# Relation-id constant set-up: Pool iota writes, the Vector follow-up, and their use in the edge-coefficient one-hots

A Trainium2 kernel in raw Bass, reviewed for correctness before it was run.

## The reference

~~~python
import numpy as np
import jax
import jax.numpy as jnp
def _softmax(x, axis=-1):
    return jax.nn.softmax(x, axis=axis)
def _gelu(x):
    return jax.nn.gelu(x, approximate=True)
def _silu(x):
    return jax.nn.silu(x)
def _sigmoid(x):
    return jax.nn.sigmoid(x)
def _layernorm(x, axis=-1, eps=1e-05):
    m = jnp.mean(x, axis=axis, keepdims=True)
    v = jnp.var(x, axis=axis, keepdims=True)
    return (x - m) / jnp.sqrt(v + eps)
def _scatter_add(tgt, idx, src, axis=0):
    return tgt.at[idx].add(src)
def _segment_sum(src, seg, n):
    return jax.ops.segment_sum(src, seg, n)
kernel_name = 'mk_gnn_resnorm_d2_gnn_r32_7c126a'
def setup_inputs(seed: int=0):
    np.random.seed(seed)
    _w = jnp.asarray
    def _rec_inputs():
        import jax
        import jax.numpy as jnp
        _gk = jax.random.key(seed)
        x = -0.000202 + 1 * jax.random.normal(jax.random.fold_in(_gk, 1), (3125, 128), jnp.float32)
        _s = jax.random.randint(jax.random.fold_in(_gk, 2), (25000,), 0, 3125, jnp.int32)
        _d = jax.random.randint(jax.random.fold_in(_gk, 3), (25000,), 0, 3125, jnp.int32)
        _loop = jnp.arange(3125, dtype=jnp.int32)
        src = jnp.concatenate([_s, _d, _loop])
        dst = jnp.concatenate([_d, _s, _loop])
        _o = jnp.argsort(dst, stable=True)
        src = src[_o]
        dst = dst[_o]
        edge_type_32 = jax.random.randint(jax.random.fold_in(_gk, 13), (53125,), 0, 32, jnp.int32)
        edge_weight1 = jax.random.uniform(jax.random.fold_in(_gk, 14), (53125, 1), jnp.float32, 0.0, 0.999998)
        return (x, src, dst, edge_type_32, edge_weight1)
    x, src, dst, edge_type_32, edge_weight1 = _rec_inputs()
    def _L0_gnn_setup():
        import jax, jax.numpy as jnp
        import numpy as np
        N_NODES = 50000
        N_EDGES = 25000
        IN_DIM = 128
        HID_DIM = 128
        BN_EPS = 1e-05
        key = jax.random.key(seed)
        ks = jax.random.split(key, 7)
        x = jax.random.normal(ks[0], (N_NODES, IN_DIM), dtype=jnp.float32)
        edge_index = jax.random.randint(ks[1], (2, N_EDGES), 0, N_NODES, dtype=jnp.int32)
        edge_attr = jax.random.uniform(ks[2], (N_EDGES, 1), dtype=jnp.float32)
        W = jax.random.normal(ks[3], (IN_DIM, HID_DIM), dtype=jnp.float32) / np.sqrt(IN_DIM)
        b = jnp.zeros((HID_DIM,), dtype=jnp.float32)
        gamma = jnp.ones((HID_DIM,), dtype=jnp.float32)
        beta = jnp.zeros((HID_DIM,), dtype=jnp.float32)
        return {'x': x, 'edge_index': edge_index, 'edge_attr': edge_attr, 'W': W, 'b': b, 'gamma': gamma, 'beta': beta}
    _L0_gnn_all = _L0_gnn_setup()
    _L0_gnn_in = {k: v for k, v in _L0_gnn_all.items() if k in ('W', 'b', 'gamma', 'beta')}
    del _L0_gnn_all
    def _L1_gnn_setup():
        import jax, jax.numpy as jnp
        import numpy as np
        N_NODES = 50000
        N_EDGES = 15625
        IN_FEAT = 128
        OUT_FEAT = 128
        NUM_RELS = 32
        NUM_BASES = 8
        key = jax.random.key(seed)
        ks = jax.random.split(key, 8)
        h = jax.random.normal(ks[0], (N_NODES, IN_FEAT), dtype=jnp.float32)
        src = jax.random.randint(ks[1], (N_EDGES,), 0, N_NODES, dtype=jnp.int32)
        dst = jax.random.randint(ks[2], (N_EDGES,), 0, N_NODES, dtype=jnp.int32)
        etype = jax.random.randint(ks[3], (N_EDGES,), 0, NUM_RELS, dtype=jnp.int32)
        norm = jax.random.uniform(ks[4], (N_EDGES, 1), dtype=jnp.float32)
        weight = jax.random.normal(ks[5], (NUM_BASES, IN_FEAT, OUT_FEAT), dtype=jnp.float32) * 0.05
        w_comp = jax.random.normal(ks[6], (NUM_RELS, NUM_BASES), dtype=jnp.float32) * 0.3
        bias_param = jax.random.normal(ks[7], (OUT_FEAT,), dtype=jnp.float32) * 0.05
        return {'h': h, 'src': src, 'dst': dst, 'etype': etype, 'norm': norm, 'weight': weight, 'w_comp': w_comp, 'bias_param': bias_param}
    _L1_gnn_all = _L1_gnn_setup()
    _L1_gnn_in = {k: v for k, v in _L1_gnn_all.items() if k in ('weight', 'w_comp', 'bias_param')}
    del _L1_gnn_all
    return {'x': x, 'src': src, 'dst': dst, 'edge_type_32': edge_type_32, 'edge_weight1': edge_weight1, 'L0_gnn_W': _L0_gnn_in['W'], 'L0_gnn_b': _L0_gnn_in['b'], 'L0_gnn_gamma': _L0_gnn_in['gamma'], 'L0_gnn_beta': _L0_gnn_in['beta'], 'L1_gnn_weight': _L1_gnn_in['weight'], 'L1_gnn_w_comp': _L1_gnn_in['w_comp'], 'L1_gnn_bias_param': _L1_gnn_in['bias_param']}
def reference(x, src, dst, edge_type_32, edge_weight1, L0_gnn_W, L0_gnn_b, L0_gnn_gamma, L0_gnn_beta, L1_gnn_weight, L1_gnn_w_comp, L1_gnn_bias_param):
    import jax
    import jax.numpy as jnp
    def _L0_gnn_ref(x, edge_index, edge_attr, W, b, gamma, beta):
        import jax, jax.numpy as jnp
        import numpy as np
        N_NODES = 50000
        N_EDGES = 25000
        IN_DIM = 128
        HID_DIM = 128
        BN_EPS = 1e-05
        n = x.shape[0]
        loop = jnp.arange(n, dtype=edge_index.dtype)
        src = jnp.concatenate([edge_index[0], loop])
        dst = jnp.concatenate([edge_index[1], loop])
        deg = jax.ops.segment_sum(jnp.ones_like(dst, dtype=x.dtype), dst, num_segments=n)
        dinv = jnp.where(deg > 0, jax.lax.rsqrt(deg), 0.0)
        norm = dinv[src] * dinv[dst]
        h = x @ W
        msg = h[src] * norm[:, None]
        agg = jax.ops.segment_sum(msg, dst, num_segments=n) + b
        y = jax.nn.relu(agg)
        mean = jnp.mean(y, axis=0)
        var = jnp.var(y, axis=0)
        return gamma * (y - mean) * jax.lax.rsqrt(var + BN_EPS) + beta
    def _L1_gnn_ref(h, src, dst, etype, norm, weight, w_comp, bias_param):
        import jax, jax.numpy as jnp
        import numpy as np
        N_NODES = 50000
        N_EDGES = 15625
        IN_FEAT = 128
        OUT_FEAT = 128
        NUM_RELS = 32
        NUM_BASES = 8
        hsrc = h[src]
        coef = w_comp[etype]
        msg = jnp.zeros((hsrc.shape[0], weight.shape[2]), dtype=h.dtype)
        for b in range(weight.shape[0]):
            msg = msg + hsrc @ weight[b] * coef[:, b][:, None]
        msg = msg * norm
        node_repr = jax.ops.segment_sum(msg, dst, num_segments=h.shape[0])
        node_repr = node_repr + bias_param
        return jax.nn.relu(node_repr)
    edge_index = jnp.stack([src, dst])
    x = _layernorm(x + _L0_gnn_ref(x, edge_index, edge_weight1, L0_gnn_W, L0_gnn_b, L0_gnn_gamma, L0_gnn_beta), axis=-1)
    x = _layernorm(x + _L1_gnn_ref(x, src, dst, edge_type_32, edge_weight1, L1_gnn_weight, L1_gnn_w_comp, L1_gnn_bias_param), axis=-1)
    return x
_drawn_inputs = setup_inputs
def setup_inputs(seed=0):
    import zlib
    import numpy as np
    out = dict(_drawn_inputs(seed))
    spreads = {'L0_gnn_b': (0.0, 0.1), 'L0_gnn_gamma': (1.0, 0.2), 'L0_gnn_beta': (0.0, 0.1)}
    factors = {}
    for name, (base, spread) in spreads.items():
        noise = np.random.default_rng([zlib.crc32(name.encode()), seed]).standard_normal(out[name].shape)
        drawn = base * np.exp(spread * noise) if base else spread * noise
        out[name] = jnp.asarray(drawn.astype(out[name].dtype))
    for name, factor in factors.items():
        out[name] = (out[name] * factor).astype(out[name].dtype)
    return out
~~~

## The kernel before

This version failed with a data race:

~~~text
RaceCondition: Serialization hazard (Pool instruction with Q7 core 2 writing SBUF partitions 32-47 then Pool instruction with Q7 core 0 writing SBUF partitions 32-47): the earlier instruction is Pool instruction #20 and engine Pool is only synchronized with Pool instructions through #13 when the current instruction issues; two Q7 cores both reading, or both writing, the same 16 SBUF partitions at the same time can corrupt data and hang the Pool engine (seen on trn2 hardware). Make the Pool engine wait for the earlier instruction's completion before it issues the current one.
Earlier instruction:
I-175 :  PL Iota out=[dt.float32@iota_win_set:[[12, 128], [1, 12]]] pattern=[[1, 12]] base=0 channel_multiplier=0 
Current instruction:
I-178 :  PL Iota out=[dt.float32@rel_id_set+32:[[1, 32], [1, 1]]] pattern=[[0, 1]] base=0 channel_multiplier=1 
~~~

~~~python
from contextlib import ExitStack
import concourse.bass as bass
import numpy as np
from concourse import mybir
F32 = mybir.dt.float32
BF16 = mybir.dt.bfloat16
FP16 = mybir.dt.float16
I32 = mybir.dt.int32
ALU = mybir.AluOpType
ACT = mybir.ActivationFunctionType
AX_X = mybir.AxisListType.X
P = 128
EPS = 1e-5
def gnn_kernel(nc, x, src, dst, etype, eweight, w0, b0, gamma, beta, w1, wcomp, b1, out, x1_dram):
    N, D = x.shape
    E = src.shape[0]
    K = w1.shape[0]
    R = wcomp.shape[0]
    assert D == P
    TILES = -(-E // P)
    UNIT = 32
    TILES = -(-TILES // UNIT) * UNIT
    HB = -(-N // P)
    NTAIL = N - (HB - 1) * P
    NPAD = HB * P
    WIN = 12
    LAST_BASE = NPAD - WIN
    PASSES = -(-N // WIN) + 1
    KEYS = HB * WIN
    BATCH = 16
    NB = TILES // BATCH
    BW = BATCH * WIN
    TG = -(-TILES // P)
    TLAST = TILES - (TG - 1) * P
    FULL_ROWS = E // P - (TG - 1) * P
    REST = E % P
    HALF = 8
    RING = 2 * HALF
    GROUPS = P // R
    GT = TILES // GROUPS
    CT = 13
    CHUNKS = GT // CT
    assert GT % CT == 0 and CT * GROUPS * K <= 512 and TLAST == 32 and 0 < REST
    with ExitStack() as ctx:
        def sb(name, shape, dt):
            return ctx.enter_context(nc.sbuf_tensor(name, shape, dt))
        def ps(name, shape, dt=F32):
            return ctx.enter_context(nc.psum_tensor(name, shape, dt))
        def sem(name):
            return ctx.enter_context(nc.semaphore(name))
        ident = sb("ident", [P, P], F32)
        ones = sb("ones", [P, P], F32)
        iota_row = sb("iota_row", [P, P], FP16)
        iota_keys = sb("iota_keys", [P, KEYS], FP16)
        iota_blk = sb("iota_blk", [P, HB], F32)
        iota_win = sb("iota_win", [P, WIN], F32)
        win_ends = sb("win_ends", [1, PASSES], F32)
        rel_id = sb("rel_id", [P, 1], F32)
        X = sb("X", [P, HB, D], F32)
        W0 = sb("W0", [P, D], F32)
        W1 = sb("W1", [P, K, D], F32)
        b0_all = sb("b0_all", [P, D], F32)
        gamma_all = sb("gamma_all", [P, D], F32)
        beta_all = sb("beta_all", [P, D], F32)
        b1_all = sb("b1_all", [P, D], F32)
        wblk = sb("wblk", [P, GROUPS, K], F32)
        ew_t = sb("ew_t", [P, TG, P], F32)
        base_t = sb("base_t", [P, TG], F32)
        max_t = sb("max_t", [P, TG], F32)
        rel = sb("rel", [P, TILES], F32)
        relw = sb("relw", [P, TILES], F32)
        ew = sb("ew", [P, TILES], F32)
        src_i = sb("src_i", [P, TILES], I32)
        ohw = sb("ohw", [P, TILES, WIN], BF16)
        zeros = sb("zeros", [P, P], BF16)
        base_row0 = sb("base_row0", [1, TG * P], F32)
        coef = sb("coef", [P, TILES, K], F32)
        base_row = sb("base_row", [1, TG * P], F32)
        span_row = sb("span_row", [1, TG * P], F32)
        base_i = sb("base_i", [1, TG * P], I32)
        span_max = sb("span_max", [1, 1], F32)
        npass_f = sb("npass_f", [1, 1], F32)
        npass_i = sb("npass_i", [1, 1], I32)
        dinv = sb("dinv", [P, HB], F32)
        Xs = sb("Xs", [P, HB, D], F32)
        OHS = 2 * BATCH
        stage0 = sb("stage0", [P, 2, 2, BATCH], F32)
        sums_all = sb("sums", [P, K * NPAD], F32)
        sums = sums_all[:, :].rearrange("p (k n) -> p k n", k=K)
        sum0 = sums_all[:, 0:NPAD]
        def inside(at, dt, *dims, space=sums_all, size=K * NPAD):
            words = -(-int(np.prod(dims)) * (4 if dt in (F32, I32) else 2) // 4)
            assert at + words <= size
            names = "abcd"[:len(dims)]
            view = space[:, at:at + words].bitcast(dt).rearrange(
                f"p ({' '.join(names)}) -> p {' '.join(names)}", **dict(zip(names, dims)))
            return view, at + words
        at = NPAD
        Xp = []
        for _ in range(3):
            part, at = inside(at, BF16, HB, D)
            Xp.append(part)
        counts, at = inside(at, BF16, 2, HB, BW)
        types, at = inside(at, I32, CT * P)
        oh_type, at = inside(at, F32, CT * P)
        dst_ti, at = inside(at, I32, TG, P)
        src_ti, at = inside(at, I32, TG, P)
        dst_t, at = inside(at, F32, TG, P)
        src_t, at = inside(at, F32, TG, P)
        rel_t, at = inside(at, F32, TG, P)
        hist_at = at
        oh_src, at = inside(at, BF16, OHS, P)
        oh_key, at = inside(at, BF16, OHS, KEYS)
        hist_lo, at = inside(hist_at, BF16, 16, P)
        oh_blk, at = inside(at, BF16, TILES, HB)
        idx = sb("idx", [P, 2, HALF], I32)
        ring_words = RING * D + RING * K * WIN
        rings = sb("rings", [P, ring_words], F32)
        G, at = inside(0, F32, RING, D, space=rings, size=ring_words)
        S, at = inside(at, F32, RING, K, WIN, space=rings, size=ring_words)
        keylo, at = inside(0, F32, 2, TILES, space=rings, size=ring_words)
        src_hi, at = inside(at, F32, TILES, space=rings, size=ring_words)
        valid, at = inside(at, F32, TILES, space=rings, size=ring_words)
        int_a, at = inside(at, I32, TILES, space=rings, size=ring_words)
        dst_lo, at = inside(at, F32, TILES, space=rings, size=ring_words)
        dst_hi, at = inside(at, F32, TILES, space=rings, size=ring_words)
        stats = sb("stats", [P, HB, 6], F32)
        mv = sb("mv", [P, HB, 2], F32)
        rstd = sb("rstd", [P, HB], F32)
        bn_a = sb("bn_a", [P, D], F32)
        bn_b = sb("bn_b", [P, D], F32)
        eps_c = sb("eps_c", [P, 1], F32)
        Y = sb("Y", [P, HB, D], F32)
        ring_ps = [ps(f"ring_ps{i}", [P, 512]) for i in range(4)]
        z_ps = [ps(f"z_ps{i}", [P, 512]) for i in range(2)]
        misc = [ps(f"misc{i}", [P, 512]) for i in range(2)]
        s_iota = sem("s_iota")
        s_const = sem("s_const")
        s_pad = sem("s_pad")
        s_ldst = sem("s_ldst")
        s_lsrc = sem("s_lsrc")
        s_lew = sem("s_lew")
        s_lx = sem("s_lx")
        s_lw = sem("s_lw")
        s_types = sem("s_types")
        s_dve = sem("s_dve")
        s_tr = sem("s_tr")
        s_tab = sem("s_tab")
        s_prep = sem("s_prep")
        s_hist = sem("s_hist")
        s_histmm = sem("s_histmm")
        s_oht = sem("s_oht")
        s_cmm = sem("s_cmm")
        s_cev = sem("s_cev")
        s_deg = sem("s_deg")
        s_act = sem("s_act")
        s_xs = sem("s_xs")
        s_xT = sem("s_xT")
        s_xTc = sem("s_xTc")
        s_key = sem("s_key")
        s_stage0 = sem("s_stage0")
        s_oh = sem("s_oh")
        s_cnt_mm = sem("s_cnt_mm")
        s_cnt = sem("s_cnt")
        s_z = sem("s_z")
        s_zadd = sem("s_zadd")
        s_zself = sem("s_zself")
        s_turn = sem("s_turn")
        s_y = sem("s_y")
        s_yev = sem("s_yev")
        s_bn = sem("s_bn")
        s_x1 = sem("s_x1")
        s_x1st = sem("s_x1st")
        s_stage1 = sem("s_stage1")
        s_g = [sem(f"s_g{i}") for i in range(RING)]
        s_S = sem("s_S")
        s_mm = sem("s_mm")
        s_add = sem("s_add")
        s_fin = sem("s_fin")
        s_fev = sem("s_fev")
        s_outr = sem("s_outr")
        s_out = sem("s_out")
        s_ohw = sem("s_ohw")
        s_zero = sem("s_zero")
        def passes(eng):
            eng.wait_ge(s_prep, 1)
            return eng.value_load(npass_i[0:1, 0:1], min_val=1, max_val=PASSES)
        def block_rows(h):
            return P if h < HB - 1 else NTAIL
        def edges_by_tile(a):
            full = (TG - 1) * P * P
            return (a[0:full].rearrange("(g t p) -> t g p", t=P, p=P),
                    a[full:full + FULL_ROWS * P].rearrange("(t p) -> t p", p=P),
                    a[full + FULL_ROWS * P:E].rearrange("(t p) -> t p", t=1))
        block = ctx.enter_context(nc.Block())
        @block.sync
        def _(sp):
            def load_edges(tile, a, signal):
                main, rows, rest = edges_by_tile(a)
                sp.dma_start(tile[:, 0:TG - 1, :], main).then_inc(signal, 16)
                sp.dma_start(tile[0:FULL_ROWS, TG - 1, :], rows).then_inc(signal, 16)
                sp.dma_start(tile[FULL_ROWS:FULL_ROWS + 1, TG - 1, 0:REST], rest).then_inc(signal, 16)
            sp.wait_ge(s_pad, 1)
            load_edges(dst_ti, dst, s_ldst)
            load_edges(src_ti, src, s_lsrc)
            load_edges(ew_t, eweight.rearrange("e o -> (e o)"), s_lew)
            for c in range(CHUNKS):
                if c == 0:
                    sp.wait_ge(s_pad, 2)
                else:
                    sp.wait_ge(s_oht, c)
                for g in range(GROUPS):
                    e0 = (g * GT + c * CT) * P
                    n = min(CT * P, E - e0)
                    sp.dma_start(types[g * R:(g + 1) * R, 0:n],
                                 etype[e0:e0 + n].partition_broadcast(R)).then_inc(s_types, 16)
            sp.wait_ge(s_x1, 1)
            sp.dma_start(x1_dram[0:(HB - 1) * P, :].rearrange("(h p) f -> p h f", p=P),
                         Xs[:, 0:HB - 1, :]).then_inc(s_x1st, 16)
            sp.dma_start(x1_dram[(HB - 1) * P:N, :], Xs[0:NTAIL, HB - 1, :]).then_inc(s_x1st, 16)
            for h in range(HB):
                sp.wait_ge(s_outr, h + 1)
                n = block_rows(h)
                sp.dma_start(out[h * P:h * P + n, :], Y[0:n, h, :]).then_inc(s_out, 16)
            sp.wait_ge(s_out, 16 * HB)
        @block.gpsimd
        def _(pool):
            g = nc.gpsimd
            g.memset(dst_ti[:, TG - 1, :], -1)
            g.memset(src_ti[:, TG - 1, :], 0)
            g.memset(ew_t[:, TG - 1, :], 0.0).then_inc(s_pad, 1)
            g.memset(types[:, :], 0).then_inc(s_pad, 1)
            g.memset(X[:, HB - 1, :], 0.0)
            g.memset(wblk[:, :, :], 0.0).then_inc(s_pad, 1)
            g.memset(ones[:, :], 1.0)
            g.memset(zeros[:, :], 0.0)
            g.memset(ident[:, :], 0.0).then_inc(s_iota, 1)
            pool.wait_ge(s_iota, 1)
            g.affine_select(out=ident[:, :], in_=ident[:, :], compare_op=ALU.not_equal, fill=1.0, base=0,
                            pattern=[[-1, P]], channel_multiplier=1)
            g.memset(eps_c[:, :], EPS)
            imprecise = dict(allow_small_or_imprecise_dtypes=True)
            g.iota(iota_row[:, :], [[1, P]], base=0, channel_multiplier=0, **imprecise)
            g.iota(iota_keys[:, :], [[1, KEYS]], base=1, channel_multiplier=0, **imprecise)
            g.iota(iota_blk[:, :], [[1, HB]], base=0, channel_multiplier=0, **imprecise)
            g.iota(iota_win[:, :], [[1, WIN]], base=0, channel_multiplier=0, **imprecise)
            g.iota(win_ends[:, :], [[WIN, PASSES]], base=WIN, channel_multiplier=0, **imprecise)
            for r in range(GROUPS):
                last = g.iota(rel_id[r * R:(r + 1) * R, :], [[0, 1]], base=0, channel_multiplier=1, **imprecise)
            last.then_inc(s_const, 1)
            n_pass = passes(pool)
            with pool.Fori(0, n_pass) as w:
                pool.wait_ge(s_key, w + 1)
                pool.sem_inc(s_turn)
                with pool.Fori(0, NB // 2) as i:
                    for b in range(2):
                        m = w * NB + i * 2 + b
                        pool.wait_ge(s_oh, (m + 1) * BATCH)
                        g.tensor_copy(stage0[:, b, :, :],
                                      keylo[:, :, bass.ds((i * 2 + b) * BATCH, BATCH)]).then_inc(s_stage0, 1)
            pool.wait_ge(s_zself, n_pass * TILES + 1)
            pool.sem_inc(s_turn)
            g.memset(sums_all[:, NPAD:], 0.0)
            pool.wait_ge(s_y, HB)
            g.memset(sum0, 0.0).then_inc(s_zero, 1)
            pool.wait_ge(s_x1st, 32)
            with pool.Fori(0, n_pass) as w:
                with pool.Fori(0, TILES // RING) as i:
                    for b in range(2):
                        pool.wait_ge(s_stage1, w * (TILES // HALF) + i * 2 + b + 1)
                        pool.sem_inc(s_turn)
                        for j in range(HALF):
                            q = b * HALF + j
                            g.indirect_dma_start(G[:, q, :], None, x1_dram[:, :],
                                                 bass.IndirectOffsetOnAxis(ap=idx[:, b, j:j + 1], axis=0)
                                                 ).then_inc(s_g[q], 16)
        @block.scalar
        def _(act):
            a = nc.scalar
            act.dma_start(X[:, 0:HB - 1, :],
                          x[0:(HB - 1) * P, :].rearrange("(h p) f -> p h f", p=P)).then_inc(s_lx, 16)
            act.dma_start(W0[:, :], w0).then_inc(s_lw, 16)
            act.dma_start(W1[:, :, :], w1.rearrange("k f o -> f k o")).then_inc(s_lw, 16)
            for vec, tile in ((b0, b0_all), (gamma, gamma_all), (beta, beta_all), (b1, b1_all)):
                act.dma_start(tile[:, :], vec.partition_broadcast(P)).then_inc(s_lw, 16)
            act.wait_ge(s_pad, 3)
            act.dma_start(X[0:NTAIL, HB - 1, :], x[(HB - 1) * P:N, :]).then_inc(s_lx, 16)
            for g in range(GROUPS):
                act.dma_start(wblk[g * R:(g + 1) * R, g, :], wcomp).then_inc(s_lw, 16)
            act.wait_ge(s_histmm, TILES + 16)
            a.activation(dinv[:, :], misc[1][:, 0:HB], ACT.Sqrt, bias=ones[:, 0:1]).then_inc(s_deg, 1)
            act.wait_ge(s_xs, 1)
            a.copy(Xp[0][:, :, :], Xs[:, :, :]).then_inc(s_act, 1)
            act.wait_ge(s_xs, 2)
            a.copy(Xp[1][:, :, :], Y[:, :, :]).then_inc(s_act, 1)
            for q in range(-(-HB // 4)):
                n = min(4, HB - 4 * q)
                act.wait_ge(s_xT, q + 1)
                a.copy(sum0[:, 4 * q * P:(4 * q + n) * P], z_ps[q % 2][:, 0:n * P]).then_inc(s_xTc, 1)
            act.sem_inc(s_cnt, 4)
            n_pass = passes(act)
            with act.Fori(0, n_pass) as w:
                with act.Fori(0, NB // 2) as i:
                    for b in range(2):
                        m = w * NB + i * 2 + b
                        act.wait_ge(s_z, m + 1)
                        for j in range(BATCH):
                            act.wait_ge(s_cnt_mm, m * BATCH + (OHS + j + 1))
                            a.copy(counts[:, b, :, j * WIN:(j + 1) * WIN],
                                   ring_ps[j % 4][:, 0:KEYS].rearrange("p (h j) -> p h j", j=WIN)
                                   ).then_inc(s_cnt, 1)
            for q in range(-(-HB // 4)):
                n = min(4, HB - 4 * q)
                act.wait_ge(s_yev, 4 * q + n)
                a.activation(Y[:, 4 * q:4 * q + n, :], Y[:, 4 * q:4 * q + n, :], ACT.Relu).then_inc(s_act, 1)
            n_act = 2 + -(-HB // 4)
            act.wait_ge(s_bn, 1)
            a.activation(Xs[:, :, :], Y[:, :, :], ACT.Square).then_inc(s_act, 1)
            act.wait_ge(s_bn, 2)
            a.activation(bn_b[:, :], misc[1][:, 0:D], ACT.Sqrt, bias=eps_c[:, :], scale=1.0 / N).then_inc(s_act, 1)
            act.wait_ge(s_bn, 3)
            a.activation(rstd[:, :], mv[:, :, 1], ACT.Sqrt, bias=eps_c[:, :]).then_inc(s_act, 1)
            with act.Fori(0, n_pass) as w:
                with act.Fori(0, TILES // RING) as i:
                    for b in range(2):
                        t0 = i * RING + b * HALF
                        act.wait_ge(s_mm, w * TILES + t0 + HALF)
                        a.copy(idx[:, b, :], src_i[:, bass.ds(t0, HALF)]).then_inc(s_stage1, 1)
            for h in range(HB):
                act.wait_ge(s_fev, h + 1)
                a.activation(rstd[:, h:h + 1], mv[:, h, 1:2], ACT.Sqrt, bias=eps_c[:, :]).then_inc(s_act, 1)
        @block.tensor
        def _(pe):
            t = nc.tensor
            pe.wait_ge(s_const, 1)
            pe.wait_ge(s_tab, 1)
            for k, col in ((0, base_t), (1, max_t)):
                for g in range(TG):
                    last = t.matmul(misc[k][0:1, g * P:(g + 1) * P], col[:, g:g + 1], ident[:, :],
                                    start=True, stop=True)
            last.then_inc(s_tr, 1)
            pe.wait_ge(s_lew, 48)
            for k, by_tile in enumerate((rel_t, src_t, dst_t, ew_t)):
                for g in range(TG):
                    n = P if g < TG - 1 else TLAST
                    last = t.transpose(ring_ps[k][:, g * P:g * P + n], by_tile[0:n, g, :], ident[0:n, 0:n])
                last.then_inc(s_tr, 1)
            pe.wait_ge(s_tab, 2)
            t.matmul(misc[1][:, 0:HB], zeros[:, :], zeros[:, 0:HB], start=True, stop=False,
                     skip_group_check=True)
            pe.sem_inc(s_histmm, 16)
            with pe.Fori(0, TILES // 16) as i:
                for j in range(16):
                    pe.wait_ge(s_hist, i * 16 + (16 + j + 1))
                    t.matmul(misc[1][:, 0:HB], hist_lo[:, j, :], oh_blk[:, bass.ds(i * 16 + j, 1), :],
                             start=False, stop=False, skip_group_check=True).then_inc(s_histmm, 1)
            pe.wait_ge(s_lw, 16 * (6 + GROUPS))
            for c in range(CHUNKS):
                pe.wait_ge(s_oht, c + 1)
                if c >= 1:
                    pe.wait_ge(s_cev, c)
                for j in range(CT):
                    last = t.matmul(misc[0][:, j * GROUPS * K:(j + 1) * GROUPS * K],
                                    oh_type[:, j * P:(j + 1) * P], wblk[:, :, :].rearrange("p g k -> p (g k)"),
                                    start=True, stop=True)
                last.then_inc(s_cmm, 1)
            pe.wait_ge(s_xs, 1)
            for q in range(-(-HB // 4)):
                if q >= 2:
                    pe.wait_ge(s_xTc, q - 1)
                for j in range(min(4, HB - 4 * q)):
                    last = t.transpose(z_ps[q % 2][:, j * P:(j + 1) * P], Xs[:, 4 * q + j, :], ident[:, :])
                last.then_inc(s_xT, 1)
            pe.wait_ge(s_xTc, -(-HB // 4))
            pe.sem_inc(s_cnt_mm, OHS)
            pe.sem_inc(s_z, 2)
            pe.sem_inc(s_mm, RING)
            def count(m, b, js=range(BATCH)):
                for j in js:
                    pe.wait_ge(s_oh, m * BATCH + (OHS + j + 1))
                    pe.wait_ge(s_cnt, m * BATCH + (j + 1))
                    t.matmul(ring_ps[j % 4][:, 0:KEYS], oh_src[:, b * BATCH + j, :],
                             oh_key[:, b * BATCH + j, :], start=True, stop=True).then_inc(s_cnt_mm, 1)
            def aggregate(m, b):
                pe.wait_ge(s_cnt, m * BATCH + (4 + BATCH))
                pe.wait_ge(s_zadd, m + 1)
                for h in range(HB):
                    for k in range(3):
                        last = t.matmul(z_ps[b][:, 0:BW], Xp[k][:, h, :], counts[:, b, h, :],
                                        start=(h == 0 and k == 0), stop=(h == HB - 1 and k == 2))
                last.then_inc(s_z, 1)
            n_pass = passes(pe)
            pe.wait_ge(s_act, 2)
            pe.wait_ge(s_xs, 3)
            with pe.Fori(0, n_pass) as w:
                count(w * NB, 0)
                with pe.Fori(0, NB // 2 - 1) as i:
                    m = w * NB + i * 2
                    count(m + 1, 1)
                    aggregate(m, 0)
                    count(m + 2, 0)
                    aggregate(m + 1, 1)
                m = w * NB + (NB - 2)
                count(m + 1, 1)
                aggregate(m, 0)
                aggregate(m + 1, 1)
            pe.wait_ge(s_zself, n_pass * TILES + 1)
            for h in range(HB):
                if h >= 4:
                    pe.wait_ge(s_yev, h - 3)
                t.matmul(ring_ps[h % 4][:, 0:D], sum0[:, h * P:(h + 1) * P], W0[:, :],
                         start=True, stop=True).then_inc(s_y, 1)
            for k in range(2):
                vals = Y if k == 0 else Xs
                if k == 1:
                    pe.wait_ge(s_act, 2 + -(-HB // 4) + 1)
                for h in range(HB):
                    if k == 0:
                        pe.wait_ge(s_act, 2 + h // 4 + 1)
                    n = block_rows(h)
                    last = t.matmul(misc[k][:, 0:D], ones[0:n, :], vals[0:n, h, :], start=(h == 0), stop=(h == HB - 1))
                last.then_inc(s_y, 1)
            with pe.Fori(0, n_pass) as w:
                with pe.Fori(0, TILES // RING) as i:
                    for j in range(RING):
                        done = w * TILES + i * RING + (j + 1)
                        if j % HALF == 0:
                            pe.wait_ge(s_S, (w * (TILES // RING) + i) * 2 + (j // HALF + 1))
                        pe.wait_ge(s_add, done)
                        pe.wait_ge(s_g[j], (w * (TILES // RING) + i) * 16 + 16)
                        t.matmul(ring_ps[j % 4][:, 0:K * WIN], G[:, j, :],
                                 S[:, j, :, :].rearrange("p k j -> p (k j)"),
                                 start=True, stop=True).then_inc(s_mm, 1)
            pe.wait_ge(s_add, n_pass * TILES + 4)
            for h in range(HB):
                if h >= 4:
                    pe.wait_ge(s_fin, h - 3)
                for k in range(K):
                    last = t.matmul(ring_ps[h % 4][:, 0:D], sums[:, k, h * P:(h + 1) * P], W1[:, k, :],
                                    start=(k == 0), stop=(k == K - 1))
                last.then_inc(s_y, 1)
        @block.vector
        def _(dve):
            v = nc.vector
            chain = [0]
            def done(ins):
                chain[0] += 1
                ins.then_inc(s_dve, 1)
                dve.wait_ge(s_dve, chain[0])
            dve.wait_ge(s_const, 1)
            dve.wait_ge(s_ldst, 48)
            done(v.tensor_copy(dst_t[:, :, :], dst_ti[:, :, :]))
            done(v.tensor_scalar(rel_t[:, :, :], dst_t[:, :, :], 0.0, 8192.0, ALU.is_lt, ALU.mult))
            done(v.tensor_tensor(rel_t[:, :, :], rel_t[:, :, :], dst_t[:, :, :], ALU.add))
            v.tensor_reduce(max_t[:, :], dst_t[:, :, :], AX_X, ALU.max)
            done(v.tensor_reduce(base_t[:, :], rel_t[:, :, :], AX_X, ALU.min))
            done(v.tensor_scalar(base_t[:, :], base_t[:, :], float(LAST_BASE), None, ALU.min))
            for g in range(TG):
                last = v.tensor_scalar(rel_t[:, g, :], dst_t[:, g, :], base_t[:, g:g + 1], None, ALU.subtract)
            dve.wait_ge(s_lsrc, 48)
            last = v.tensor_copy(src_t[:, :, :], src_ti[:, :, :])
            last.then_inc(s_tab, 1)
            dve.wait_ge(s_tr, 1)
            v.tensor_copy(base_i[:, :], misc[0][0:1, :])
            v.tensor_copy(base_row0[:, :], misc[0][0:1, :])
            done(v.tensor_copy(base_row[:, :], misc[0][0:1, :]))
            done(v.tensor_tensor(span_row[:, :], misc[1][0:1, :], base_row[:, :], ALU.subtract))
            done(v.tensor_reduce(span_max[:, :], span_row[:, :], AX_X, ALU.max))
            done(v.tensor_scalar(win_ends[:, :], win_ends[:, :], span_max[:, :], None, ALU.is_le))
            done(v.tensor_reduce(npass_f[:, :], win_ends[:, :], AX_X, ALU.add))
            done(v.tensor_scalar(npass_f[:, :], npass_f[:, :], 1.0, None, ALU.add))
            v.tensor_copy(npass_i[:, :], npass_f[:, :]).then_inc(s_prep, 1)
            dve.wait_ge(s_tr, 4)
            cols = slice(0, TILES)
            v.tensor_copy(relw[:, :], ring_ps[0][:, cols])
            v.tensor_copy(rel[:, :], ring_ps[0][:, cols])
            v.tensor_copy(src_i[:, :], ring_ps[1][:, cols])
            done(v.tensor_copy(int_a[:, :], ring_ps[2][:, cols]))
            done(v.tensor_scalar(src_hi[:, :].bitcast(I32), int_a[:, :], 7, 31, ALU.logical_shift_right, ALU.bitwise_and))
            v.tensor_copy(dst_hi[:, :], src_hi[:, :].bitcast(I32))
            done(v.tensor_scalar(int_a[:, :], int_a[:, :], 127, None, ALU.bitwise_and))
            v.tensor_copy(dst_lo[:, :], int_a[:, :])
            done(v.tensor_scalar(int_a[:, :], src_i[:, :], 127, None, ALU.bitwise_and))
            v.tensor_copy(keylo[:, 1, :], int_a[:, :])
            done(v.tensor_scalar(int_a[:, :], src_i[:, :], 7, None, ALU.logical_shift_right))
            v.tensor_copy(src_hi[:, :], int_a[:, :])
            dve.wait_ge(s_tr, 5)
            done(v.tensor_copy(ew[:, :], ring_ps[3][:, cols]))
            done(v.tensor_tensor(oh_blk[:, :, :], iota_blk[:, :].unsqueeze(1).to_broadcast([P, TILES, HB]),
                                 dst_hi[:, :].unsqueeze(2).to_broadcast([P, TILES, HB]), ALU.is_equal)
                 )
            dve.sem_inc(s_tab, 1)
            dve.sem_inc(s_hist, 16)
            with dve.Fori(0, TILES // 16) as i:
                for j in range(16):
                    if j == 0:
                        dve.wait_ge(s_histmm, i * 16 + 16)
                    v.tensor_scalar(hist_lo[:, j, :], iota_row[:, :], dst_lo[:, bass.ds(i * 16 + j, 1)], None,
                                    ALU.is_equal).then_inc(s_hist, 1)
            for c in range(CHUNKS):
                dve.wait_ge(s_types, 16 * GROUPS * (c + 1))
                if c >= 1:
                    dve.wait_ge(s_cmm, c)
                v.tensor_scalar(oh_type[:, :], types[:, :], rel_id[:, :], None, ALU.is_equal).then_inc(s_oht, 1)
                dve.wait_ge(s_cmm, c + 1)
                for g in range(GROUPS):
                    t0 = g * GT + c * CT
                    last = v.tensor_tensor(
                        coef[:, t0:t0 + CT, :],
                        misc[0][:, 0:CT * GROUPS * K].rearrange("p (j g k) -> p j g k", g=GROUPS, k=K)[:, :, g, :],
                        ew[:, t0:t0 + CT].unsqueeze(2).to_broadcast([P, CT, K]), ALU.mult)
                last.then_inc(s_cev, 1)
            dve.wait_ge(s_deg, 1)
            done(v.reciprocal(dinv[:, :], dinv[:, :]))
            dve.wait_ge(s_lx, 32)
            v.tensor_tensor(Xs[:, :, :], X[:, :, :], dinv[:, :].unsqueeze(2).to_broadcast([P, HB, D]),
                            ALU.mult).then_inc(s_xs, 1)
            dve.wait_ge(s_act, 1)
            v.tensor_tensor(Y[:, :, :], Xs[:, :, :], Xp[0][:, :, :], ALU.subtract).then_inc(s_xs, 1)
            dve.wait_ge(s_act, 2)
            v.tensor_tensor(Xp[2][:, :, :], Y[:, :, :], Xp[1][:, :, :], ALU.subtract).then_inc(s_xs, 1)
            n_pass = passes(dve)
            def next_windows():
                v.tensor_scalar(relw[:, :], relw[:, :], float(-WIN), None, ALU.add).then_inc(s_ohw, 1)
                v.tensor_scalar(base_row[:, :], base_row[:, :], float(WIN), float(LAST_BASE),
                                ALU.add, ALU.min).then_inc(s_ohw, 1)
            def first_windows():
                done(v.tensor_copy(relw[:, :], rel[:, :]))
                done(v.tensor_copy(base_row[:, :], base_row0[:, :]))
            def one_hots(m, b):
                dve.wait_ge(s_stage0, m + 1)
                dve.wait_ge(s_cnt_mm, (m + 1) * BATCH)
                for j in range(BATCH):
                    q = b * BATCH + j
                    v.tensor_scalar(oh_src[:, q, :], iota_row[:, :], stage0[:, b, 1, j:j + 1], None, ALU.is_equal)
                    v.tensor_scalar(oh_key[:, q, :], iota_keys[:, :], stage0[:, b, 0, j:j + 1], None,
                                    ALU.is_equal).then_inc(s_oh, 1)
            def add_batch(w, i, b):
                m = w * NB + i * 2 + b
                for j in range(BATCH):
                    tile = (i * 2 + b) * BATCH + j
                    at = v.value_load(base_i[0:1, bass.ds(tile, 1)], min_val=0, max_val=LAST_BASE)
                    if j == 0:
                        dve.wait_ge(s_z, m + 3)
                    dve.wait_ge(s_zself, w * TILES + tile + 1)
                    ins = v.tensor_tensor(sum0[:, bass.ds(at, WIN)], sum0[:, bass.ds(at, WIN)],
                                          z_ps[b][:, j * WIN:(j + 1) * WIN], ALU.add)
                    ins.then_inc(s_zself, 1)
                dve.wait_ge(s_zself, w * TILES + (tile + 2))
                dve.sem_inc(s_zadd, 1)
            dve.sem_inc(s_zadd, 2)
            dve.sem_inc(s_zself, 1)
            dve.sem_inc(s_oh, OHS)
            dve.wait_ge(s_xTc, -(-HB // 4))
            with dve.Fori(0, n_pass) as w:
                v.tensor_scalar(valid[:, :], relw[:, :], 0.0, None, ALU.is_ge).then_inc(s_ohw, 1)
                v.scalar_tensor_tensor(keylo[:, 0, :], src_hi[:, :], float(WIN), relw[:, :], ALU.mult,
                                       ALU.add).then_inc(s_ohw, 1)
                dve.wait_ge(s_ohw, w * 6 + 2)
                v.scalar_tensor_tensor(valid[:, :], relw[:, :], float(WIN - 1), valid[:, :], ALU.is_le,
                                       ALU.mult).then_inc(s_ohw, 1)
                dve.wait_ge(s_ohw, w * 6 + 3)
                v.scalar_tensor_tensor(keylo[:, 0, :], keylo[:, 0, :], 1.0, valid[:, :], ALU.add,
                                       ALU.mult).then_inc(s_key, 1)
                one_hots(w * NB, 0)
                one_hots(w * NB + 1, 1)
                with dve.Fori(0, NB // 2 - 1) as i:
                    one_hots(w * NB + i * 2 + 2, 0)
                    add_batch(w, i, 0)
                    one_hots(w * NB + i * 2 + 3, 1)
                    add_batch(w, i, 1)
                add_batch(w, NB // 2 - 1, 0)
                add_batch(w, NB // 2 - 1, 1)
                next_windows()
                dve.wait_ge(s_ohw, w * 6 + 5)
                v.tensor_copy(base_i[:, :], base_row[:, :]).then_inc(s_ohw, 1)
                dve.wait_ge(s_ohw, w * 6 + 6)
                dve.sem_inc(s_turn)
            dve.wait_ge(s_lw, 16 * (6 + GROUPS))
            for h in range(HB):
                dve.wait_ge(s_y, h + 1)
                v.scalar_tensor_tensor(Y[:, h, :], ring_ps[h % 4][:, 0:D], dinv[:, h:h + 1], b0_all[:, :],
                                       ALU.mult, ALU.add).then_inc(s_yev, 1)
            dve.wait_ge(s_y, HB + 1)
            done(v.tensor_scalar(bn_a[:, :], misc[0][:, 0:D], 1.0 / N, None, ALU.mult))
            v.tensor_tensor(Y[:, :, :], Y[:, :, :], bn_a[:, :].unsqueeze(1).to_broadcast([P, HB, D]),
                            ALU.subtract).then_inc(s_bn, 1)
            v.tensor_tensor(X[:, :, :], X[:, :, :], beta_all[:, :].unsqueeze(1).to_broadcast([P, HB, D]), ALU.add)
            dve.wait_ge(s_y, HB + 2)
            dve.sem_inc(s_bn, 1)
            dve.wait_ge(s_act, 2 + -(-HB // 4) + 2)
            done(v.reciprocal(bn_b[:, :], bn_b[:, :]))
            done(v.tensor_tensor(bn_b[:, :], bn_b[:, :], gamma_all[:, :], ALU.mult))
            done(v.tensor_tensor(Y[:, :, :], Y[:, :, :], bn_b[:, :].unsqueeze(1).to_broadcast([P, HB, D]), ALU.mult))
            done(v.tensor_tensor(Y[:, :, :], Y[:, :, :], X[:, :, :], ALU.add))
            for h in range(HB):
                last = v.bn_stats(stats[:, h, :], Y[:, h, :])
            done(last)
            for h in range(HB):
                last = v.bn_aggr(mv[:, h, :], stats[:, h, :])
            last.then_inc(s_bn, 1)
            dve.wait_ge(s_act, 2 + -(-HB // 4) + 3)
            done(v.reciprocal(rstd[:, :], rstd[:, :]))
            for h in range(HB):
                last = v.tensor_scalar(Xs[:, h, :], Y[:, h, :], mv[:, h, 0:1], rstd[:, h:h + 1],
                                       ALU.subtract, ALU.mult)
            last.then_inc(s_x1, 1)
            dve.wait_ge(s_zero, 1)
            first_windows()
            done(v.tensor_copy(base_i[:, :], base_row[:, :]))
            dve.sem_inc(s_add, 4)
            with dve.Fori(0, n_pass) as w:
                v.tensor_tensor(ohw[:, :, :], relw[:, :].unsqueeze(2).to_broadcast([P, TILES, WIN]),
                                iota_win[:, :].unsqueeze(1).to_broadcast([P, TILES, WIN]),
                                ALU.is_equal).then_inc(s_tab, 1)
                dve.wait_ge(s_tab, w + 3)
                dve.sem_inc(s_turn)
                with dve.Fori(0, TILES // RING) as i:
                    for b in range(2):
                        t0 = i * RING + b * HALF
                        dve.wait_ge(s_mm, w * TILES + t0 + HALF)
                        v.tensor_tensor(
                            S[:, b * HALF:(b + 1) * HALF, :, :],
                            ohw[:, bass.ds(t0, HALF), :].unsqueeze(2).to_broadcast([P, HALF, K, WIN]),
                            coef[:, bass.ds(t0, HALF), :].unsqueeze(3).to_broadcast([P, HALF, K, WIN]),
                            ALU.mult).then_inc(s_S, 1)
                    for j in range(RING):
                        tile = i * RING + j
                        at = v.value_load(base_i[0:1, bass.ds(tile, 1)], min_val=0, max_val=LAST_BASE)
                        dve.wait_ge(s_mm, w * TILES + tile + (RING + 1))
                        dve.wait_ge(s_add, w * TILES + tile + 4)
                        v.tensor_tensor(sums[:, :, bass.ds(at, WIN)], sums[:, :, bass.ds(at, WIN)],
                                        ring_ps[j % 4][:, 0:K * WIN].rearrange("p (k j) -> p k j", j=WIN),
                                        ALU.add).then_inc(s_add, 1)
                dve.wait_ge(s_add, (w + 1) * TILES + 4)
                v.tensor_scalar(relw[:, :], relw[:, :], float(-WIN), None, ALU.add).then_inc(s_key, 1)
                v.tensor_scalar(base_row[:, :], base_row[:, :], float(WIN), float(LAST_BASE),
                                ALU.add, ALU.min).then_inc(s_key, 1)
                dve.wait_ge(s_key, n_pass + w * 3 + 2)
                v.tensor_copy(base_i[:, :], base_row[:, :]).then_inc(s_key, 1)
                dve.wait_ge(s_key, n_pass + w * 3 + 3)
                dve.sem_inc(s_turn)
            for h in range(HB):
                dve.wait_ge(s_y, HB + 2 + h + 1)
                ins = v.tensor_tensor(Y[:, h, :], ring_ps[h % 4][:, 0:D], b1_all[:, :], ALU.add)
                ins.then_inc(s_fin, 1)
                dve.wait_ge(s_fin, h + 1)
                done(v.scalar_tensor_tensor(Y[:, h, :], Y[:, h, :], 0.0, Xs[:, h, :], ALU.max, ALU.add))
                done(v.bn_stats(stats[:, h, :], Y[:, h, :]))
                v.bn_aggr(mv[:, h, :], stats[:, h, :]).then_inc(s_fev, 1)
                dve.wait_ge(s_fev, h + 1)
                dve.wait_ge(s_act, 2 + -(-HB // 4) + 3 + h + 1)
                done(v.reciprocal(rstd[:, h:h + 1], rstd[:, h:h + 1]))
                v.tensor_scalar(Y[:, h, :], Y[:, h, :], mv[:, h, 0:1], rstd[:, h:h + 1],
                                ALU.subtract, ALU.mult).then_inc(s_outr, 1)
_INS = ['x', 'src', 'dst', 'edge_type_32', 'edge_weight1', 'L0_gnn_W', 'L0_gnn_b', 'L0_gnn_gamma',
        'L0_gnn_beta', 'L1_gnn_weight', 'L1_gnn_w_comp', 'L1_gnn_bias_param']
_OUTS = [((3125, 128), 'float32')]
def kernel(**inputs):
    import numpy as _np
    import concourse.bacc as _bacc
    from concourse import mybir as _mybir
    from concourse.bass_utils import run_bass_kernel_spmd as _run
    nc = _bacc.Bacc("TRN2", target_bir_lowering=False, num_devices=1)
    arrays, args = {}, []
    for name in _INS:
        a = _np.ascontiguousarray(inputs[name])
        arrays[f"in_{name}_dram"] = a
        args.append(nc.dram_tensor(f"in_{name}_dram", a.shape, _mybir.dt.from_np(a.dtype), kind="ExternalInput").ap())
    for i, (shape, dtype) in enumerate(_OUTS):
        dt = _mybir.dt.from_np(_np.dtype(dtype))
        args.append(nc.dram_tensor(f"out_{i}_dram", shape, dt, kind="ExternalOutput").ap())
    args.append(nc.dram_tensor("x1_dram", _OUTS[0][0], _mybir.dt.float32, kind="Internal").ap())
    gnn_kernel(nc, *args)
    r = _run(nc, [arrays], core_ids=[0])
    got = tuple(r.results[0][f"out_{i}_dram"] for i in range(len(_OUTS)))
    return got[0]
~~~

## The change

Each partition needs its relation number, partition modulo 32, for the one-hot of edge types. The earlier code wrote it with four Pool iotas on 32-partition slices. The new code writes one full-height integer iota of the partition number, masks it with 31 on the Vector engine and casts it into `rel_id`. The Pool engine then never writes a slice that starts away from partition 0.

~~~diff
--- before.py
+++ after.py
@@ -54,8 +54,9 @@
         iota_keys = sb("iota_keys", [P, KEYS], FP16)
         iota_blk = sb("iota_blk", [P, HB], F32)
         iota_win = sb("iota_win", [P, WIN], F32)
         win_ends = sb("win_ends", [1, PASSES], F32)
+        part_id = sb("part_id", [P, 1], I32)
         rel_id = sb("rel_id", [P, 1], F32)
         X = sb("X", [P, HB, D], F32)
         W0 = sb("W0", [P, D], F32)
         W1 = sb("W1", [P, K, D], F32)
@@ -244,11 +245,9 @@
             g.iota(iota_keys[:, :], [[1, KEYS]], base=1, channel_multiplier=0, **imprecise)
             g.iota(iota_blk[:, :], [[1, HB]], base=0, channel_multiplier=0, **imprecise)
             g.iota(iota_win[:, :], [[1, WIN]], base=0, channel_multiplier=0, **imprecise)
             g.iota(win_ends[:, :], [[WIN, PASSES]], base=WIN, channel_multiplier=0, **imprecise)
-            for r in range(GROUPS):
-                last = g.iota(rel_id[r * R:(r + 1) * R, :], [[0, 1]], base=0, channel_multiplier=1, **imprecise)
-            last.then_inc(s_const, 1)
+            g.iota(part_id[:, :], [[0, 1]], base=0, channel_multiplier=1).then_inc(s_const, 1)
             n_pass = passes(pool)
             with pool.Fori(0, n_pass) as w:
                 pool.wait_ge(s_key, w + 1)
                 pool.sem_inc(s_turn)
@@ -447,8 +446,10 @@
                 chain[0] += 1
                 ins.then_inc(s_dve, 1)
                 dve.wait_ge(s_dve, chain[0])
             dve.wait_ge(s_const, 1)
+            done(v.tensor_scalar(part_id[:, :], part_id[:, :], R - 1, None, ALU.bitwise_and))
+            v.tensor_copy(rel_id[:, :], part_id[:, :])
             dve.wait_ge(s_ldst, 48)
             done(v.tensor_copy(dst_t[:, :, :], dst_ti[:, :, :]))
             done(v.tensor_scalar(rel_t[:, :, :], dst_t[:, :, :], 0.0, 8192.0, ALU.is_lt, ALU.mult))
             done(v.tensor_tensor(rel_t[:, :, :], rel_t[:, :, :], dst_t[:, :, :], ALU.add))
~~~

## The check

The check is the build for the chip, then a run in the instruction-level simulator with its race detector on. The run must end, and the outputs must be finite and agree with the reference within bounds. The ways it can end:

A. it passes
B. a data race: two accesses to the same memory (SBUF, PSUM or DRAM) that nothing orders, a PSUM bank conflict among them
C. a semaphore race: a wait that different increments can meet, or an increment or clear that is not ordered with a wait and can change what the wait sees
D. deadlock or hang: instructions wait on each other for ever, whether the build finds the cycle, the simulator stops, or the run times out
E. NaN or inf turns up in an output or on the way
F. wrong values: finite, but they differ from the reference by more than the check allows
G. a read of memory that was never written or still holds another tile's data, or an access out of bounds
H. the build refuses the kernel: no space, an operand or instruction that the hardware rules do not allow, or a check of the builder such as low-precision accumulation
I. the chip stops the program with an error

## The review, before the run

**Pool engine, the place of the old race.** The old fault came from `rel_id[r * R:(r + 1) * R, :]`. There Q7 core 0 served partitions 32-47, while core 2 could still be writing its share of the `iota_win` iota to those partitions.

Every Pool compute output now starts at partition 0, so core k always serves 16k..16k+15. That covers the memsets, `affine_select`, the iotas, the `stage0` copy and the `sums_all` memsets. `win_ends` is partition 0 only, hence core 0. The in-place `affine_select` keeps its `s_iota` wait.

**New values.** `part_id` is I32 with base 0 and multiplier 1, giving 0..127. `bitwise_and` with `R - 1` = 31 gives 0..31 in each block of 32, which matches `wblk[g * R:(g + 1) * R, g, :]`. The same form (I32, in place, integer immediate) is used on `int_a`.

**New ordering.**
- The iota carries `s_const`, and the Vector engine waits on it first.
- The mask is wrapped in `done`, so the cast reads finished data. The new `done` shifts `chain` in Python, so later counts stay consistent.
- The `rel_id` cast has no wait of its own, but many later `done` calls precede its read in `oh_type`.
- PE still gets `ident` and `zeros` through `s_const`.

**Space.** SBUF is about 208,000 of about 212,800 bytes per partition, and one word is added. PSUM uses 8 banks as before. Views inside `sums_all` end at 25,536 of 25,600 words.

**Coefficient stage.** TILES=416, GT=104, CT=13, CHUNKS=8.
- `s_types` reaches 64 per chunk, and the next load waits `s_oht >= c`.
- `misc[0]` is guarded by `s_cmm` and `s_cev`.
- The last chunk of group 3 loads 1541 of 1664 columns. The rest holds older finite types, and `ew` is 0 there.

**Degree.** `s_histmm` starts at 16 and ends at 432, which is the ACT wait. Padded dst −1 maps to block 31, outside HB=25.

**First layer.**
- `s_oh` and `s_cnt_mm` start at 32, `s_cnt` at 4, `s_z` and `s_zadd` at 2. Batch m=2 rewrites `oh_src` only at `s_cnt_mm >= 48`, after count(0).
- A PSUM ring bank is reused at `s_cnt >= m*16+j+1`, so the copy from four tiles earlier is done.
- `z_ps[b]` is reused after `s_zadd`, which follows a wait on `s_zself`.
- Vector builds one-hots for batches 0..25 and PE counts 0..25, with no circular wait.

**Reused memory.** `oh_src`/`oh_key` overlay `hist_lo`/`oh_blk`; the Vector engine's `s_deg` wait follows the last histogram matmul. The Pool memset of `sums_all[:, NPAD:]` waits for the final `s_zself`, which follows the last aggregate. `sum0` is cleared after `s_y >= HB`. `G` and `S` overlay `keylo` and others, whose users are all finished by then.

**Second layer.**
- `s_mm` starts at 16 and `s_add` at 4. `S[b]`, `idx[b]` and `G[q]` are reused only after the eight matmuls that used them.
- Each gather slot has its own semaphore, waited at a full multiple of 16.
- `x1_dram` is read after `s_x1st >= 32`, two complete stores.

**Values and initial data.** The window base is clamped to 3188, and clamped windows add zeros. 128 edges at mean degree 17 should normally fit a 12-node window, and extra passes also count correctly. Padded rows are zeroed and excluded from the batch sums by `block_rows`. `s_act` counts 2, 9, 10, 11, 12 match the waits.

**Least trusted place.** The stopped run reached only the early Pool constants, so that report says nothing about the later phases. The weakest link there is Pool's `sum0` memset followed by `indirect_dma_start`. No Pool wait on `s_zero` separates them, but their data do not overlap and the Vector engine waits on `s_zero` before using the sums. The unstopped histogram group in `misc[1]` comes next; it uses `skip_group_check=True`.

A 0.78, B 0.08, C 0.02, D 0.03, E 0.01, F 0.04, G 0.01, H 0.02, I 0.01

Forecast: A

## The result

The version failed with a data race.

~~~text
RaceCondition: Single-core race (core 0)
WRITE(rings) without proper synchronization with prior op READ(rings) which is DVE instruction #30, but this WRITE is only synchronized with DVE instructions through #29.
Prior Instruction I-2392 : DVE TensorCopy wait:S[s_dve]>=15 out=[dt.float32@rings_set+2080:[[3584, 128], [1, 416]]] in=[dt.int32@rings_set+1664:[[3584, 128], [1, 416]]] 
Current Instruction I-2393 : DVE TensorScalarPtr out=[dt.int32@rings_set+1664:[[3584, 128], [1, 416]]] in=[dt.int32@src_i_set:[[416, 128], [1, 416]], 127] op0=AluOpType.bitwise_and reverse0=False op1=AluOpType.bypass reverse1=False apply_transpose=False is_tensor_scalar_addr=False is_scalar_tensor_tensor=False is_tensor_tensor_scan=False negate_second_output=False  update:S[s_dve]++1
~~~

## The repair

A later version passed the same check. Against the failing version:

~~~diff
--- before.py
+++ after.py
@@ -478,13 +478,13 @@
             v.tensor_copy(src_i[:, :], ring_ps[1][:, cols])
             done(v.tensor_copy(int_a[:, :], ring_ps[2][:, cols]))
             done(v.tensor_scalar(src_hi[:, :].bitcast(I32), int_a[:, :], 7, 31, ALU.logical_shift_right, ALU.bitwise_and))
-            v.tensor_copy(dst_hi[:, :], src_hi[:, :].bitcast(I32))
+            done(v.tensor_copy(dst_hi[:, :], src_hi[:, :].bitcast(I32)))
             done(v.tensor_scalar(int_a[:, :], int_a[:, :], 127, None, ALU.bitwise_and))
-            v.tensor_copy(dst_lo[:, :], int_a[:, :])
+            done(v.tensor_copy(dst_lo[:, :], int_a[:, :]))
             done(v.tensor_scalar(int_a[:, :], src_i[:, :], 127, None, ALU.bitwise_and))
-            v.tensor_copy(keylo[:, 1, :], int_a[:, :])
+            done(v.tensor_copy(keylo[:, 1, :], int_a[:, :]))
             done(v.tensor_scalar(int_a[:, :], src_i[:, :], 7, None, ALU.logical_shift_right))
-            v.tensor_copy(src_hi[:, :], int_a[:, :])
+            done(v.tensor_copy(src_hi[:, :], int_a[:, :]))
             dve.wait_ge(s_tr, 5)
             done(v.tensor_copy(ew[:, :], ring_ps[3][:, cols]))
             done(v.tensor_tensor(oh_blk[:, :, :], iota_blk[:, :].unsqueeze(1).to_broadcast([P, TILES, HB]),
~~~

## Why

**The fault.** `int_a` is one scratch view, and the Vector engine fills it four times. Two of those refills follow a read that nothing waits for. The reported pair is:

`v.tensor_copy(dst_lo[:, :], int_a[:, :])`
`done(v.tensor_scalar(int_a[:, :], src_i[:, :], 127, None, ALU.bitwise_and))`

`done` attaches an increment to its own instruction and waits after it. It puts no wait before that instruction. In the pattern "`done(write)`, plain read, `done(write)`", the first write is therefore ordered before the read, but the read is not ordered before the second write. This is a write-after-read hazard on one engine.

**Matching the message.** With TILES=416 the views in `rings` start at these words:
- `keylo` 0
- `src_hi` 832
- `valid` 1248
- `int_a` 1664
- `dst_lo` 2080

So `rings_set+1664` is `int_a` and `rings_set+2080` is `dst_lo`. I-2392 is the `dst_lo` copy and I-2393 is the next mask.

Counting Vector instructions from the top, with TG=4, the PSUM copy into `int_a` is #26 and the `src_hi` shift is #27. The `dst_hi` copy is #28, the in-place mask of `int_a` is #29 and the `dst_lo` copy is #30. The mask #29 is the fifteenth `done`, which is the `wait:S[s_dve]>=15` on I-2392. That wait covers work through #29. I-2393 prints no wait, so #30 may still be reading `int_a` when I-2393 writes it.

**A second copy of the fault.** The copy into `keylo[:, 1, :]` (#32) reads `int_a`, and the shift by 7 (#33) overwrites it with no wait between. The run stopped before reaching that pair.

**The change under review.** The two lines of the pair are the same in the earlier kernel, whose run stopped in the Pool constants. The `part_id` iota, the mask and the `rel_id` cast did not cause this race. The repair keeps them, and that version passes, so they did remove the Pool hazard.

**The repair.** Wrapping the `dst_lo` copy in `done` makes the engine wait for that read to complete before the next mask is issued. This is real ordering and not a silencing of the check. Wrapping the `keylo` copy does the same for the second pair.

The other two wraps appear unnecessary for this fault. The `dst_hi` copy reads `src_hi`, which is rewritten only at #34, after waits on later instructions. The `src_hi` copy is the last reader of `int_a` before `rings` is reused much later, and `done` on the `ew` copy follows it closely. That rests on the tool's counting, where a wait on #29 also covers earlier instructions.

**Not settled.** The four wraps were run only together. A version with just the `dst_lo` and `keylo` wraps is not run.

## On a chip

Nothing shown settles whether a chip would suffer. The Trainium skill's page "VectorE: DVE Perf Modes" says that the flush after each Vector instruction is no data-visibility fence, but its measured failures are reads after writes, while this is a write after a read. If the mask did overtake the copy, the overtaken elements of `dst_lo` would hold low bits of `src` and the degree histogram could be wrong.

## The review in hindsight

The review chose A and gave B 0.08. It did look at `int_a`, in "The same form (I32, in place, integer immediate) is used on `int_a`", but only as a precedent for the operand form. It never listed the writers and readers of that scratch.

Its "Reused memory" paragraph mostly covers overlays between different names. It leaves out `int_a`, a single name that is rewritten several times, and the block after `dve.wait_ge(s_tr, 4)` went untraced. For the new lines the review asked whether the read followed finished data, as in "so the cast reads finished data", and for `int_a` it did not ask whether each write followed finished reads.

The plain `v.tensor_copy(dst_lo[:, :], int_a[:, :])` between two `done` writes of `int_a` was visible in the code. Knowing that `done` waits only after its own instruction, and that two instructions of one engine can need a wait between them, was enough to see the gap.

The review rightly noted that the earlier report "says nothing about the later phases". It then placed its doubt on the second-layer `sum0` memset and the `misc[1]` group, and kept A at 0.78. Its finding that the Pool set-up was now sound holds.

## What to carry to other kernels

When a scratch buffer is filled more than once, list every write and read in order, and check both that each read waits for the write and that each write waits for the last read. A helper that waits after its own instruction protects that instruction's result, but not a plain read that follows it and precedes the next overwrite. Issue order on the Vector engine did not satisfy the race detector for this write after a read. When a run stops at its first race, the code after that point is still untested, so a fix there calls for a fresh trace of the rest.
